# Edge-filtered message passing followed by two masked graph attention layers

A Trainium2 kernel in raw Bass, and a series of changes to it. Each change is traced through the code, then its result is given.

The kernel first builds node messages from 100000 edges in groups of `G` edge columns, scatters edge counts into the DRAM tensor `edge_counts`, and layer-normalises the node result into `X1`. Two attention layers then run over `CH` = 7 blocks of `D` = 448 targets, each against `NT` = 25 tiles of 125 sources. PE forms scores in PSUM, DVE adds the logarithms of the counts from `C5` and writes them to a ring of `SLOTS` score tiles, and a running maximum is spread to `MB` and subtracted before ACT takes exponentials. PE then accumulates weighted values in `AO` (bank 4) and denominators in `DEN` (bank 5), DVE normalises, and PE projects into bank 4. Each engine has its own program, and named semaphores such as `scored`, `weighted_sums`, `projected` and `attended` order them.

## The inputs

The reference program's inputs, by name, type and shape:

~~~text
x: float32 [3125, 64]
src: int32 [100000]
dst: int32 [100000]
edge_attr_16: float32 [100000, 16]
L0_gnn_W_att: float32 [64, 16]
L0_gnn_W_i: float32 [64, 64]
L0_gnn_b_i: float32 [64]
L0_gnn_W_j: float32 [64, 64]
L0_gnn_b_j: float32 [64]
L0_gnn_W_v: float32 [64, 64]
L0_gnn_b_v: float32 [64]
L0_gnn_res_dense_W: float32 [3, 64, 64]
L0_gnn_res_dense_b: float32 [3, 64]
L0_gnn_res_res_W: float32 [3, 64, 64]
L0_gnn_res_res_b: float32 [3, 64]
L0_gnn_gate: float32 [64]
L1_gnn_l1_wq: float32 [64, 128]
L1_gnn_l1_bq: float32 [128]
L1_gnn_l1_wk: float32 [64, 128]
L1_gnn_l1_bk: float32 [128]
L1_gnn_l1_wv: float32 [64, 128]
L1_gnn_l1_bv: float32 [128]
L1_gnn_l1_ws: float32 [64, 64]
L1_gnn_l1_bs: float32 [64]
L1_gnn_l2_wq: float32 [64, 128]
L1_gnn_l2_bq: float32 [128]
L1_gnn_l2_wk: float32 [64, 128]
L1_gnn_l2_bk: float32 [128]
L1_gnn_l2_wv: float32 [64, 128]
L1_gnn_l2_bv: float32 [128]
L1_gnn_l2_ws: float32 [64, 64]
L1_gnn_l2_bs: float32 [64]
~~~

## The kernel

This version passes the check below. Parts that the changes do not touch are left out, as marked.

~~~python
from contextlib import ExitStack
import concourse.bass as bass
from concourse import mybir
N = 3125
E = 100000
F = 64
R = 16
P = 125
NT = N // P
G = 8
EP = 128
EJ = -(-E // (EP * 2 * G)) * 2 * G
NG = EJ // G
SHORT = E // EP
LONGS = E - EP * SHORT
TAILG = SHORT // G
assert SHORT + 1 <= EJ and TAILG == NG - 1 and LONGS % 16 == 0
HALF = (NT + 1) // 2
HC = HALF * P
LC = HC // 5
CH = 7
LOADS = 2 * 7 + 2
BLK = 4
MW = 112
D = BLK * MW
ND = CH * D
ON = ND // MW
QN = 5
QUINTS = NT // QN
SLOTS = 30
LEAD = 4
BANKS = 6
EMPTY = 2.0 ** -60
GAP_SCALE = 4.09
GAP_BIAS = -97.2
assert ND >= N and D <= 512 and MW <= P and SLOTS % QN == 0
FILLS = 50
FILL = -(-(N * ND + 2 * EP) // (128 * FILLS))
HI = 5
LO = N // HI
LOW = LO + 7
PIECES = 3
BEHIND = 4
KC = N // 2
KEY0 = KC * (ND + 1)
EARLIER = 4 * EP
SPLIT = P // 16 * 16
BIG = 1e30
FLOOR = -1e20
HEADS = 2
EXP_LN_SET = 6
ATT = CH * NT
def build(nc, x, src, dst, edge_attr, W_att, W_i, b_i, W_j, b_j, W_v, b_v, rd_W, rd_b, rr_W, rr_b, gate,
# ... lines 54 to 58 left out
    ALU = mybir.AluOpType
    ACT = mybir.ActivationFunctionType
    AX = mybir.AxisListType.X
    layers = [(wq1, bq1, wk1, bk1, wv1, bv1, ws1, bs1), (wq2, bq2, wk2, bk2, wv2, bv2, ws2, bs2)]
    xj_dram = nc.dram_tensor("xj_rows", [N, F], f32, kind="Internal").ap()
    cnt_dram = nc.dram_tensor("edge_counts", [128 * FILLS * FILL, 1], f32, kind="Internal").ap()
# ... lines 65 to 67 left out
    with ctx:
        ctx.enter_context(nc.allow_non_contiguous_dma(reason="short bias columns"))
        def sb(name, cols, dt=f32):
            return ctx.enter_context(nc.sbuf_tensor(name, [128, cols], dt))
        sems = {}
        def sem(name):
            if name not in sems:
                sems[name] = ctx.enter_context(nc.semaphore(name))
            return sems[name]
        T = sb("scores", SLOTS * HEADS * D)
        XH = sb("nodes_and_gaps", QN * D + ON * F)
        X1t, Ht = XH[:, 0:QN * D], XH[:, QN * D:QN * D + ON * F]
        SKt = sb("dense_weights", 9 * 128)
        hTt = sb("h_features", ND)
        qTt = sb("q_features", ND)
        kTt = sb("k_features", ND)
        Vt = sb("v_nodes", NT * HEADS * F)
        Rt = sb("running_max", HEADS * D)
        MBt = sb("max_of_targets", HEADS * D)
        CL = sb("counts_and_logs", 2 * QN * D)
        WL = sb("layer_weights", 128 + 128 + 128 + 64)
        BR = sb("bias_rows", 2 * 128 + 64)
        BC = sb("bias_columns", 18)
        ident = sb("identity", 128)
        identh = sb("identity16", 128, f16)
        small = sb("small", 224)
        halfc = sb("half_column", 1)
        kh = sb("keys16", 2 * G, f16)
        identk = sb("identity_scaled16", 128, f16)
        PS = ctx.enter_context(nc.psum_tensor("PS", [128, 8, 512], f32))
        def grid(t, a, off=0, b=None, parts=128):
            return t[0:parts, off:off + a * b].rearrange("p (a b) -> p a b", b=b)
        X = CL[0:P, 2000:2000 + (NT + 1) * F].rearrange("p (j h f) -> p j h f", h=2, f=F)
        X1 = X1t[0:P, 0:NT * F].rearrange("p (t f) -> p t f", f=F)
        H = Ht[0:P, 0:NT * F].rearrange("p (t f) -> p t f", f=F)
        BD = grid(SKt, 9, 0, 128)
        BDraw = grid(T, 9, 0, 128)
        xT2 = T[:, 25000:25000 + HC]
        M = kTt[:, 0:HC]
        Z = qTt[:, 0:HC]
        LG = Vt[:, 0:HC]
        XA = hTt[:, 0:HC]
        XJ = T[:, 1200:1200 + HC]
        XJn = grid(T, NT + 1, 3000, F, P)
        cfill = CL[:, 0:FILL]
        at = [5000]
        def take(n):
            at[0] += n
            return at[0] - n
        def taken(n):
            o = take(n)
            return T[:, o:o + n]
        def taken16(n, dt):
            return taken((n + 1) // 2).bitcast(dt)
# ... lines 122 to 149 left out
        def col(n):
            sc[0] += n
            assert sc[0] <= 192
            return small[:, sc[0] - n:sc[0]]
# ... lines 154 to 160 left out
        trash = col(2)
        srch, dsth = kh[:, 0:G], kh[:, G:2 * G]
        sums = [PS[0:P, b, 0:HI * F].rearrange("p (h f) -> p h f", h=HI) for b in range(HI)]
        AGG = X
        Ts = T[0:P, :].rearrange("p (s h d) -> p s h d", s=SLOTS, h=HEADS)
        RM, MB = (t[0:P, :].rearrange("p (h d) -> p h d", h=HEADS) for t in (Rt, MBt))
        C5 = [CL[0:P, r * QN * D:(r + 1) * QN * D].rearrange("p (t d) -> p t d", t=QN) for r in range(2)]
        qT, kT = qTt[:, :], kTt[:, :]
        V = Vt[0:P, :].rearrange("p (t h c) -> p t h c", t=NT, h=HEADS)
        mrow = small[0:MW, 192:192 + BLK * HEADS]
        G5 = [XH[0:P, r * QN * D // 2:(r + 1) * QN * D // 2].bitcast(bf16).rearrange("p (t d) -> p t d", t=QN) for r in range(2)]
        DN, AOn = SKt[:, 0:D], SKt[:, D:2 * D]
        rec = DN
# ... lines 174 to 178 left out
        O = Ht[0:MW, :].rearrange("p (t f) -> p t f", t=ON)
# ... lines 180 to 183 left out
        def rows_of(l):
            return slice(F * l, F * l + F)
        def wq_(l):
            return WL[rows_of(l), 0:128]
        def wk_(l):
            return WL[rows_of(l), 128:256]
        def wv_(l):
            return WL[rows_of(l), 256:384]
        def ws_(l):
            return WL[rows_of(l), 384:448]
        skip_and_ws = WL[:, 384:448]
        def h_(l, a, n):
            return hTt[rows_of(l), a:a + n]
        def by_vector(c, i):
            return c == CH - 1 and i % QN in (1, 3, 4)
# ... lines 199 to 211 left out
        AO, DEN = PS[:, 4, 0:D], PS[:, 5, 0:D]
        lin5 = PS[:, 0:5, 0:LC]
        def qk_bank(n):
            return PS[:, n % BANKS, 0:D]
        def product(stage, a):
            return PS[:, (5 * stage + a) % 8, 0:LC]
        def cols(v, a):
            return v[:, a * LC:(a + 1) * LC]
        def five(v):
            return v.rearrange("p (a b) -> p a b", a=5)
        def edge_parts(a):
            cut = LONGS * (SHORT + 1)
            return [(slice(0, LONGS), SHORT + 1, a[0:cut]), (slice(LONGS, EP), SHORT, a[cut:E])]
        def load_features(eng, g, u):
            for q, width, rows in edge_parts(edge_attr):
                v = rows.rearrange("(p j) r -> p (j r)", p=q.stop - q.start)
                n = G * R
                if isinstance(g, int) and g == TAILG:
                    n = (width - g * G) * R
                eng.dma_start(f8[u][q, 0:n], v[:, bass.ds(g * (G * R), n)]).then_inc(sem(f"f_loaded{u}"), 16)
        def load_weights(eng, h):
            eng.wait_ge(sem("bd_zeroed"), 1)
            q = slice(64 * h, 64 * h + 64)
            for i, w in enumerate((W_i, W_j, W_v)):
                eng.dma_start(BDraw[q, i, q], w).then_inc(sem("weights_loaded"), 16)
            for i, w in ((3, rd_W), (6, rr_W)):
                eng.dma_start(BDraw[q, i:i + 3, q], w.rearrange("k g f -> g k f")).then_inc(sem("weights_loaded"), 16)
            for i, b in enumerate((b_i, b_j, b_v, gate)):
                eng.dma_start(BC[q, i:i + 1], b.rearrange("(f o) -> f o", o=1)).then_inc(sem("weights_loaded"), 16)
            for i, b in ((4, rd_b), (7, rr_b)):
                eng.dma_start(BC[q, i:i + 3], b.rearrange("k f -> f k")).then_inc(sem("weights_loaded"), 16)
        block = ctx.enter_context(nc.Block())
        @block.sync
        def _(sp):
            xv = x.rearrange("(t p) f -> p t f", p=P)
            for q in (slice(0, SPLIT), slice(SPLIT, P)):
                sp.dma_start(X[q, :, 0, :], xv[q, 0:HALF, :]).then_inc(sem("x_loaded"), 16)
                sp.dma_start(X[q, 0:NT - HALF, 1, :], xv[q, HALF:NT, :]).then_inc(sem("x_loaded"), 16)
            load_weights(sp, 0)
            sp.wait_ge(sem("edges_padded"), 2)
            for a, dest in ((src, src_i), (dst, dst_i)):
                for q, width, keys in edge_parts(a):
                    sp.dma_start(dest[q, 0:width], keys.rearrange("(p j) -> p j", p=q.stop - q.start)
                                 ).then_inc(sem("edges_loaded"), 16)
            sp.dma_start(Watt, W_att).then_inc(sem("watt_loaded"), 16)
            for u in range(2):
                load_features(sp, u, u)
            sp.wait_ge(sem("fills_set"), 1)
            for a in range(FILLS):
                sp.dma_start(cnt_fills[:, a, :], cfill).then_inc(sem("counts_cleared"), 16)
            for l, (wq, bq, wk, bk, wv, bv, ws, bs) in enumerate(layers):
                for w, dest in ((wq, wq_(l)), (wk, wk_(l)), (wv, wv_(l)), (ws, ws_(l))):
                    sp.dma_start(dest, w).then_inc(sem("layer_weights"), 16)
                for b, i in ((bq, 12 + l), (bk, 14 + l)):
                    sp.dma_start(BC[:, i:i + 1], b.rearrange("(f o) -> f o", o=1)).then_inc(sem("layer_weights"), 16)
                sp.dma_start(BR[:, 128 * l:128 * l + 128], bv.rearrange("(o f) -> o f", o=1).to_broadcast([128, 128])).then_inc(sem("layer_weights"), 16)
            sp.dma_start(BC[F:128, 16:17], layers[0][7].rearrange("(f o) -> f o", o=1)).then_inc(sem("layer_weights"), 16)
            sp.dma_start(BR[:, 256:320], layers[1][7].rearrange("(o f) -> o f", o=1).to_broadcast([128, F])).then_inc(sem("layer_weights"), 16)
            sp.wait_ge(sem("count_added"), 16 * EJ)
            def load(k):
                c, g = k // QUINTS % CH, k % QUINTS
                if k >= 2:
                    sp.wait_ge(sem("scored"), QN * (k - 1))
                for q in (slice(0, SPLIT), slice(SPLIT, P)):
                    sp.dma_start(C5[k % 2][q], cnt_rows[q, g * QN:(g + 1) * QN, c * D:(c + 1) * D]).then_inc(sem(f"count_loaded{k % 2}"), 16)
            sp.wait_ge(sem("sum_blocks"), 1)
            for k in range(2 * CH * QUINTS):
                load(k)
            sp.wait_ge(sem("result_ready"), 1)
            full = N // MW
            sp.dma_start(out[0:full * MW, :].rearrange("(t p) f -> p t f", p=MW), O[:, 0:full, :]).then_inc(sem("stored"), 16)
            sp.dma_start(out[full * MW:N, :], O[0:N - full * MW, full, :]).then_inc(sem("stored"), 16)
            sp.wait_ge(sem("stored"), 32)
        @block.gpsimd
        def _(pool):
# ... lines 287 to 298 left out
            nc.gpsimd.affine_select(out=low, in_=low, compare_op=ALU.is_gt, fill=1.0, base=EP,
                                    pattern=[[-1, 3 * EP]], channel_multiplier=1).then_inc(sem("low_ready"), 1)
            nc.gpsimd.iota(trash_i, pattern=[[EP, 2]], base=N * ND, channel_multiplier=1).then_inc(sem("trash_iota"), 1)
            def settled():
                pool.sem_inc(sem("pool_waited"), 1)
            def gather(g, u, s):
                pool.indirect_dma_start(gx[u][:, s * F:(s + 1) * F], None, xj_dram,
                                        bass.IndirectOffsetOnAxis(ap=dcur[u][:, s:s + 1], axis=0)
                                        ).then_inc(sem(f"gathered{u}"), 16)
            def scatter(h, s, index, value):
                if s % 2 == 0:
                    pool.wait_ge(sem("count_added"), 16 * G * h + 16 * s)
                    settled()
                pool.indirect_dma_start(cnt_dram, bass.IndirectOffsetOnAxis(ap=index[:, s:s + 1], axis=0),
                                        value[:, s:s + 1], None, compute_op=ALU.add
                                        ).then_inc(sem("count_added"), 16)
            def group(g, u, scatters):
                pool.wait_ge(sem("targets_staged"), g + 1)
                if scatters:
                    pool.wait_ge(sem("counts_staged"), 2 * (g - BEHIND) + 2)
                settled()
                for s in range(0, G, 2):
                    if scatters:
                        for e in range(2):
                            scatter(g - BEHIND, s + e, cidx[u], cnt[u])
                    for e in range(2):
                        gather(g, u, s + e)
            pool.wait_ge(sem("xj_stored"), 32)
            for g in range(BEHIND):
                group(g, g % 2, False)
# ... lines 329 to 344 left out
        def _(act):
            ssp_n, lin_n = [0], [0]
            def load_exp_ln():
                act.add_instruction(mybir.InstLoadActFuncSet(name=nc.get_next_instruction_name(), engine=mybir.EngineType.Activation, act_func_set_id=EXP_LN_SET, ins=[], outs=[]))
            load_exp_ln()
            load_weights(act, 1)
            def ssp(z):
                k = ssp_n[0]
                ssp_n[0] += 1
                act.wait_ge(sem("ssp_done"), k)
                nc.scalar.activation(LG, z, ACT.Abs).then_inc(sem("ssp_abs"), 1)
                act.wait_ge(sem("ssp_abs"), k + 1)
                nc.scalar.activation(LG, LG, ACT.Exp, scale=-1.0).then_inc(sem("ssp_exp"), 1)
                act.wait_ge(sem("ssp_exp"), k + 1)
                nc.scalar.activation(LG, LG, ACT.Ln, scale=0.5, bias=halfc[:, :]).then_inc(sem("ssp_ln"), 1)
            def lin_bias(b):
                lin_n[0] += 1
                act.wait_ge(sem("lin_done"), lin_n[0])
                act.wait_ge(sem("ssp_done"), ssp_n[0])
                nc.scalar.activation(five(Z), lin5, ACT.Identity, bias=BC[:, b:b + 1]).then_inc(sem("lin_used"), 1)
                act.wait_ge(sem("lin_used"), lin_n[0])
# ... lines 366 to 393 left out
            def copy_fT(g):
                act.wait_ge(sem("fT_in_psum"), g + 1)
                act.wait_ge(sem("g_in_psum"), g)
                nc.scalar.activation(fT, PS[:, 7, 0:EP], ACT.Copy).then_inc(sem("fT_copied"), 1)
            def edge_group(g, last):
                act.wait_ge(sem("messages"), g + 1)
                nc.scalar.activation(pieces[:, 0, :], msg, ACT.Copy).then_inc(sem("piece1"), 1)
                act.wait_ge(sem("left1"), g + 1)
                nc.scalar.activation(pieces[:, 1, :], left, ACT.Copy).then_inc(sem("piece2"), 1)
                if not last:
                    copy_fT(g + 1)
# ... lines 405 to 417 left out
            for k in range(4):
                for a in range(5):
# ... lines 420 to 426 left out
                    act.wait_ge(sem("block_abs"), n + 1)
                    nc.scalar.activation(cols(LG, a), cols(LG, a), ACT.Exp, scale=-1.0).then_inc(sem("block_exp"), 1)
                    act.wait_ge(sem("block_exp"), n + 1)
                    nc.scalar.activation(cols(LG, a), cols(LG, a), ACT.Ln, scale=0.5, bias=halfc[:, :]).then_inc(sem("block_ln"), 1)
            act.wait_ge(sem("y_in_psum"), 1)
            for h in range(2):
                nc.scalar.activation(H[:, HALF * h:HALF * h + 12, :].rearrange("p (a b) f -> p a b f", a=3),
                                     PS[0:P, 0:3, :].rearrange("p a (b h f) -> p a b h f", h=2, f=F)[:, :, :, h, :],
                                     ACT.Copy).then_inc(sem("y_nodes"), 1)
            nc.scalar.activation(H[:, 12, :], PS[0:P, 3, 0:F], ACT.Copy).then_inc(sem("y_nodes"), 1)
            def ln_act(k, rows, squares, var):
                act.wait_ge(sem("ln_centered"), k + 1)
                nc.scalar.activation(squares, rows, ACT.Square).then_inc(sem("ln_squared"), 1)
                act.wait_ge(sem("ln_var"), k + 1)
                nc.scalar.activation(var, var, ACT.Sqrt).then_inc(sem("ln_std"), 1)
            ln_act(0, H, lnsq, lnvar)
            load_exp_ln()
            for b in range(7):
                n = min(4, NT - 4 * b)
                act.wait_ge(sem("h_block"), b + 1)
                nc.scalar.activation(hTt[0:F, 4 * b * P:(4 * b + n) * P], PS[0:F, b, 0:n * P], ACT.Copy
                                     ).then_inc(sem("hT_copied"), 1)
            def logs(k):
                act.wait_ge(sem(f"count_loaded{k % 2}"), 32 * (k // 2 + 1))
                nc.scalar.activation(C5[k % 2], C5[k % 2], ACT.Ln, scale=2.0).then_inc(sem("logged"), 1)
                act.wait_ge(sem("logged"), k + 1)
                if k >= 2:
                    act.wait_ge(sem("scores_in_psum"), QN * (k - 1))
                nc.scalar.activation(G5[k % 2], C5[k % 2], ACT.Exp, scale=-GAP_SCALE, bias=BC[0:P, 17:18]).then_inc(sem("gaps_ready"), 1)
            act.wait_ge(sem("gap_bias_set"), 1)
            for l in range(2):
                act.wait_ge(sem("bias_scaled"), 1)
                for c in range(CH):
                    act.wait_ge(sem("qk_in_psum"), 2 * (CH * l + c) + 2)
                    nc.scalar.activation(qT[:, c * D:(c + 1) * D], qk_bank(2 * c + 1), ACT.Identity, scale=0.125, bias=BC[:, 12 + l:13 + l]
                                         ).then_inc(sem("q_copied"), 1)
                if l == 0:
                    for k in range(2):
                        logs(k)
                def spread(c):
                    act.wait_ge(sem("max_in_psum"), l * CH + c + 1)
                    nc.scalar.activation(MB, PS[0:P, 6:8, 0:D], ACT.Copy).then_inc(sem("max_spread"), 1)
                def exps(c, i):
                    act.wait_ge(sem("shifted_by_vector" if by_vector(c, i) else "shifted"), shifts[l, c, i])
                    t = Ts[:, (l * ATT + c * NT + i) % SLOTS]
                    nc.scalar.activation(t, t, ACT.Exp).then_inc(sem("weighed"), 1)
                def copy_sums(c):
                    act.wait_ge(sem("weighted_sums"), l * ATT + (c + 1) * NT)
                    nc.scalar.activation(DN, DEN, ACT.Copy).then_inc(sem("sums_out"), 1)
                def next_h(c):
                    act.wait_ge(sem("projected"), l * CH + c + 1)
                    nc.scalar.activation(h_(1, c * D, D), PS[F:128, 4, 0:D], ACT.Identity, bias=BC[F:128, 16:17]).then_inc(sem("attended"), 1)
                for c in range(CH + 1):
                    if c:
                        spread(c - 1)
                    for i in range(NT):
                        if c:
                            exps(c - 1, i)
                        if l == 0 and c >= 2 and i == 0:
                            next_h(c - 2)
                        k = QUINTS * (l * CH + c) + i // QN + 2
                        if c < CH and i % QN == 2 and k < 2 * CH * QUINTS:
                            logs(k)
                    if c:
                        copy_sums(c - 1)
                if l == 0:
                    next_h(CH - 1)
            ln_act(1, O, osq, ovar)
        @block.vector
        def _(dve):
            ssp_n, lin_n = [0], [0]
            def ssp(z, dest):
                ssp_n[0] += 1
                dve.wait_ge(sem("ssp_ln"), ssp_n[0])
                nc.vector.scalar_tensor_tensor(dest, z, 0.0, LG, ALU.max, ALU.add).then_inc(sem("ssp_done"), 1)
            chain = [0]
            def link(ins):
                chain[0] += 1
                ins.then_inc(sem("vector_chain"), 1)
                dve.wait_ge(sem("vector_chain"), chain[0])
            nc.vector.memset(BC[:, 17:18], GAP_BIAS).then_inc(sem("gap_bias_set"), 1)
            nc.vector.memset(halfc[:, :], 0.5).then_inc(sem("half_set"), 1)
            nc.vector.memset(X[:, HALF - 1, 1, :], 0.0).then_inc(sem("pad_zeroed"), 1)
            dve.wait_ge(sem("ident_ready"), 1)
            nc.vector.tensor_copy(identh[:, :], ident[:, :]).then_inc(sem("ident16_ready"), 1)
            nc.vector.tensor_scalar(identk[:, :], ident[:, :], float(ND), None, ALU.mult).then_inc(sem("ident16_ready"), 1)
            for k in range(HI):
                nc.vector.memset(hi_k[:, k, :], float(k)).then_inc(sem("hi_numbers"), 1)
# ... lines 515 to 520 left out
            def prepare_edges():
                dve.wait_ge(sem("edges_loaded"), 64)
                nc.vector.tensor_scalar(srch_all, src_i, float(-KC), None, ALU.add).then_inc(sem("edges_ready"), 1)
                nc.vector.tensor_scalar(dsth_all, dst_i, float(-KC), None, ALU.add).then_inc(sem("edges_ready"), 1)
                nc.vector.tensor_copy(dstf_all, dst_i).then_inc(sem("vector_chain"), 1)
                chain[0] += 1
                link(nc.vector.tensor_copy(srcf_all, src_i))
                nc.vector.scalar_tensor_tensor(key_all, srcf_all, float(ND), dstf_all, ALU.mult, ALU.add).then_inc(sem("vector_chain"), 1)
                chain[0] += 1
                link(nc.vector.tensor_scalar(hi_all, srcf_all, float(LO), None, ALU.is_ge))
                for k in range(2, HI + 1):
                    link(nc.vector.scalar_tensor_tensor(hi_all, srcf_all, float(k * LO), hi_all, ALU.is_ge, ALU.add))
                nc.vector.scalar_tensor_tensor(lo_all, hi_all, float(-LO), srcf_all, ALU.mult, ALU.add).then_inc(sem("edges_ready"), 1)
                for e in range(2):
                    link(nc.vector.tensor_scalar(trash_all[:, e:EJ:2], key_all[:, e:EJ:2], -1.0, trash[:, e:e + 1], ALU.mult, ALU.add))
                nc.vector.tensor_scalar(key_all, key_all, float(-KEY0), None, ALU.add).then_inc(sem("edges_ready"), 1)
                dve.wait_ge(sem("edges_ready"), 4)
            def stage_targets(g, u):
                nc.vector.tensor_copy(dcur[u], dst_i[:, bass.ds(g * G, G)]).then_inc(sem("targets_staged"), 1)
            def stage_counts(h, u, first):
                if not first:
                    dve.wait_ge(sem("count_added"), 16 * G * (h - 1))
                nc.vector.tensor_copy(cidx[u], cidx_all[:, bass.ds(h * G, G)]).then_inc(sem("counts_staged"), 1)
                nc.vector.tensor_copy(cnt[u], cnt_all[:, bass.ds(h * G, G)]).then_inc(sem("counts_staged"), 1)
            def stage_keys(g):
                dve.wait_ge(sem("keys_in_psum"), 2 * g)
                nc.vector.tensor_copy(srch, srch_all[:, bass.ds(g * G, G)]).then_inc(sem("keys_staged"), 1)
                nc.vector.tensor_copy(dsth, dsth_all[:, bass.ds(g * G, G)]).then_inc(sem("keys_staged"), 1)
                nc.vector.tensor_copy(keyc, key_all[:, bass.ds(g * G, G)]).then_inc(sem("key_columns"), 1)
            def dedupe(g):
# ... lines 551 to 562 left out
                dve.wait_ge(sem("moved"), g + 1)
                nc.vector.scalar_tensor_tensor(cidx_all[:, sl], key_all[:, sl], float(KEY0), moved, ALU.add, ALU.add).then_inc(sem("indexed"), 1)
            def match_low(g, s, first):
                if not first:
                    dve.wait_ge(sem("tile_summed"), G * (g - 1) + s + 1)
                nc.vector.tensor_scalar(onehot[:, s, :], iota_h, los[:, s:s + 1], None, ALU.is_equal).then_inc(sem("low_matched"), 1)
            def compute(g, u, k, first, counts, last):
                sl = bass.ds(g * G, G)
# ... lines 571 to 607 left out
            def edge_group(g, u, k, first=False, counts=None, last=False, end=False):
                if not end:
                    stage_keys(g + 1)
                compute(g, u, k, first, counts, last)
                if not end:
                    dedupe(g + 1)
# ... lines 614 to 651 left out
            for a in range(5):
                dve.wait_ge(sem("block_ln"), 15 + a + 1)
                nc.vector.scalar_tensor_tensor(cols(XA, a), cols(M, a), 0.0, cols(LG, a), ALU.max, ALU.add).then_inc(sem("block_ssp"), 1)
            for a in range(5):
                dve.wait_ge(sem("product_done"), 30 + a + 1)
                nc.vector.scalar_tensor_tensor(cols(Z, a), cols(xT2, a), BC[:, 3:4], product(6, a), ALU.mult, ALU.add
                                               ).then_inc(sem("gated"), 1)
            for a in range(5):
                dve.wait_ge(sem("gated"), a + 1)
                nc.vector.scalar_tensor_tensor(cols(Z, a), cols(Z, a), BC[:, 2:3], cols(xT2, a), ALU.add, ALU.add
                                               ).then_inc(sem("y_ready"), 1)
            def layernorm(k, rows, total, squares, var, dest):
                over = list(rows.shape)
                link(nc.vector.tensor_reduce(total, rows, AX, ALU.add))
                link(nc.vector.tensor_scalar(total, total, 1.0 / F, None, ALU.mult))
                nc.vector.tensor_tensor(rows, rows, total.unsqueeze(2).to_broadcast(over), ALU.subtract).then_inc(sem("ln_centered"), 1)
                dve.wait_ge(sem("ln_squared"), k + 1)
                link(nc.vector.tensor_reduce(var, squares, AX, ALU.add))
                nc.vector.tensor_scalar(var, var, 1.0 / F, 1e-5, ALU.mult, ALU.add).then_inc(sem("ln_var"), 1)
                dve.wait_ge(sem("ln_std"), k + 1)
                link(nc.vector.reciprocal(var, var))
                return nc.vector.tensor_tensor(dest, rows, var.unsqueeze(2).to_broadcast(over), ALU.mult)
            dve.wait_ge(sem("y_nodes"), 3)
            layernorm(0, H, lnsum, lnsq, lnvar, X1).then_inc(sem("h_ready"), 1)
            nc.vector.memset(hTt[0:F, N:ND], 0.0).then_inc(sem("hT_cleared"), 1)
            dve.wait_ge(sem("layer_weights"), 16 * LOADS)
            nc.vector.tensor_scalar(BC[:, 12:14], BC[:, 12:14], 0.125, None, ALU.mult).then_inc(sem("bias_scaled"), 1)
            link(nc.vector.memset(head_of, 0.0))
            for g in range(4):
                nc.vector.memset(head_of[32 * g:32 * g + 1, g % 2 * F:g % 2 * F + F], 1.0).then_inc(sem("patterns_set"), 1)
            for h in range(HEADS):
                q = slice(F * h, F * h + F)
                nc.vector.tensor_scalar(halves[q, :], ident[q, q], 0.5, None, ALU.mult).then_inc(sem("patterns_set"), 1)
            nc.vector.memset(ones, 1.0).then_inc(sem("patterns_set"), 1)
            nc.vector.tensor_scalar(minus[:, :], ident[:, :], -1.0, None, ALU.mult).then_inc(sem("patterns_set"), 1)
            for l in range(2):
                if l:
                    dve.wait_ge(sem("projected"), CH)
                    nc.vector.tensor_copy(WL[0:F, 384:448], ident[0:F, 0:F]).then_inc(sem("skip_set"), 1)
                for c in range(CH):
                    dve.wait_ge(sem("qk_in_psum"), 2 * (CH * l + c) + 1)
                    nc.vector.tensor_scalar(kT[:, c * D:(c + 1) * D], qk_bank(2 * c), BC[:, 14 + l:15 + l], None, ALU.add).then_inc(sem("k_copied"), 1)
                bv = BR[0:P, 128 * l:128 * l + 128]
                for b in range(7):
                    n = min(4, NT - 4 * b)
                    dve.wait_ge(sem("v_in_psum"), 7 * l + b + 1)
                    nc.vector.tensor_tensor(V[:, 4 * b:4 * b + n].rearrange("p t h c -> p t (h c)"),
                                            PS[0:P, 6 + b % 2, 0:n * 128].rearrange("p (t c) -> p t c", t=n),
                                            bv.unsqueeze(1).to_broadcast([P, n, 128]), ALU.add).then_inc(sem("v_copied"), 1)
                def score(c, i):
                    n = l * ATT + c * NT + i
                    k = n // QN
                    dve.wait_ge(sem("logged"), k + 1)
                    if n >= SLOTS:
                        dve.wait_ge(sem("weighted_sums"), n - SLOTS + 1)
                    dve.wait_ge(sem("scores_in_psum"), n + 1)
                    nc.vector.tensor_tensor(Ts[:, n % SLOTS], score_slot[n % 2],
                                            C5[k % 2][:, i % QN].unsqueeze(1).to_broadcast([P, HEADS, D]), ALU.add).then_inc(sem("scored"), 1)
                def running(c, i):
                    n = l * ATT + c * NT + i
                    done = (l * CH + c) * (NT - 1) + i - 1
                    dve.wait_ge(sem("scored"), n + 1)
                    if i > 1:
                        dve.wait_ge(sem("max_run"), done)
                    nc.vector.tensor_tensor(RM, RM if i > 1 else Ts[:, (n - 1) % SLOTS], Ts[:, n % SLOTS], ALU.max).then_inc(sem("max_run"), 1)
                def column_max(c):
                    dve.wait_ge(sem("max_moved"), l * CH + c + 1)
                    nc.vector.tensor_reduce(mrow.rearrange("p (h b) -> p h b", h=HEADS),
                                            PS[0:MW, 6:8, 0:BLK * P].rearrange("p h (b c) -> p h b c", b=BLK), AX, ALU.max
                                            ).then_inc(sem("max_reduced"), 1)
                    dve.wait_ge(sem("max_reduced"), l * CH + c + 1)
                    nc.vector.tensor_scalar(mrow, mrow, FLOOR, None, ALU.max).then_inc(sem("max_ready"), 1)
                def shift(c, i):
                    dve.wait_ge(sem("max_spread"), l * CH + c + 1)
                    t = Ts[:, (l * ATT + c * NT + i) % SLOTS]
                    nc.vector.tensor_tensor(t, t, MB, ALU.subtract).then_inc(sem("shifted_by_vector"), 1)
                def normalize(c):
                    dve.wait_ge(sem("sums_spread"), l * CH + c + 1)
                    link(nc.vector.tensor_scalar(rec, DEN, 1e-16, None, ALU.add))
                    link(nc.vector.reciprocal(rec, rec))
                    nc.vector.tensor_tensor(AOn, AO, rec, ALU.mult).then_inc(sem("normalized"), 1)
                def outputs(c):
                    dve.wait_ge(sem("projected"), l * CH + c + 1)
                    nc.vector.tensor_tensor(O[:, BLK * c:BLK * c + BLK, :], PS[0:MW, 4, 0:BLK * F].rearrange("p (t f) -> p t f", t=BLK),
                                            BR[0:MW, 256:320].unsqueeze(1).to_broadcast([MW, BLK, F]), ALU.add).then_inc(sem("attended"), 1)
                for c in range(CH + 1):
                    for i in range(NT):
                        if c < CH:
                            score(c, i)
                        if c and i == 1:
                            column_max(c - 1)
                        if c >= 2 and i == 2:
                            normalize(c - 2)
                        if c >= 2 and i == LEAD - 1 and l:
                            outputs(c - 2)
                        if c < CH and i >= 2:
                            running(c, i - 1)
                        if c < CH and i == NT - 1:
                            running(c, i)
                        if c and by_vector(c - 1, i):
                            shift(c - 1, i)
                normalize(CH - 1)
                if l:
                    outputs(CH - 1)
            dve.wait_ge(sem("attended"), 2 * CH)
            layernorm(1, O, osum, osq, ovar, O).then_inc(sem("result_ready"), 1)
        @block.tensor
        def _(pe):
            lin_n = [0]
            def lin(w, v):
                pe.wait_ge(sem("lin_used"), lin_n[0])
                lin_n[0] += 1
                for a in range(5):
                    ins = nc.tensor.matmul(PS[:, a, 0:LC], BD[:, w, :], v[:, a * LC:(a + 1) * LC], start=True, stop=True)
                ins.then_inc(sem("lin_done"), 1)
# ... lines 767 to 769 left out
            def to_features(a, name):
                for j in range(HALF):
                    ins = nc.tensor.transpose(block_at[j], a[:, j, :, :].rearrange("p h f -> p (h f)"), ident[0:P, 0:P])
                ins.then_inc(sem(name), 1)
            def to_nodes(a, name):
                for j in range(HALF):
                    ins = nc.tensor.transpose(node_at[j], a[:, j * P:(j + 1) * P], ident[:, :])
                ins.then_inc(sem(name), 1)
# ... lines 778 to 794 left out
            def match_keys(g, b):
                pe.wait_ge(sem("keys_staged"), 2 * g + 2)
                pe.wait_ge(sem("matched"), G * g + 4 * b)
                for s in range(4 * b, 4 * b + 4):
                    o = (s - 4 * b) * EP
                    nc.tensor.matmul(PS[:, 5, o:o + EP], srch[:, s:s + 1].to_broadcast([EP, EP]), identk[:, :], start=True, stop=False)
                    ins = nc.tensor.matmul(PS[:, 5, o:o + EP], dsth[:, s:s + 1].to_broadcast([EP, EP]), identh[:, :], start=False, stop=True)
                ins.then_inc(sem("keys_in_psum"), 1)
            def turn_features(g, u, k):
                pe.wait_ge(sem(f"f_loaded{u}"), 32 * (k + 1))
                pe.wait_ge(sem("fT_copied"), g)
                nc.tensor.transpose(PS[:, 7, 0:EP], f8[u], ident[:, :]).then_inc(sem("fT_in_psum"), 1)
            def filters(g):
                pe.wait_ge(sem("fT_copied"), g + 1)
                pe.wait_ge(sem("messages"), g)
                nc.tensor.matmul(PS[:, 6, :], fT, Wblk, start=True, stop=True).then_inc(sem("g_in_psum"), 1)
            def sum_tile(g, s, first):
                pe.wait_ge(sem("low_matched"), G * g + s + 1)
                pe.wait_ge(sem("tile_spread"), HI * (G * g + s + 1))
                for b in range(HI):
                    for i in range(PIECES):
                        ins = nc.tensor.matmul(PS[:, b, 0:HI * F], onehot[:, s, b * P:b * P + 128], spread[:, s, i].rearrange("p h f -> p (h f)"),
                                               start=first and s == 0 and i == 0, stop=False, skip_group_check=True)
                ins.then_inc(sem("tile_summed"), 1)
# ... lines 819 to 852 left out
            for a in range(5):
                pe.wait_ge(sem("block_ssp"), 15 + a + 1)
                nc.tensor.matmul(product(6, a), BD[:, 2, :], cols(XA, a), start=True, stop=True).then_inc(sem("product_done"), 1)
            pe.wait_ge(sem("y_ready"), 5)
            to_nodes(Z, "y_in_psum")
            pe.wait_ge(sem("layer_weights"), 16 * LOADS)
# ... lines 859 to 866 left out
            for l in range(2):
                if l:
                    pe.wait_ge(sem("attended"), CH)
                for c in range(CH):
                    for j, (w, copied) in enumerate(((wk_(l), "k_copied"), (wq_(l), "q_copied"))):
# ... lines 872 to 884 left out
                def scores(c, i):
                    n = l * ATT + c * NT + i
                    if n >= 2:
                        pe.wait_ge(sem("scored"), n - 1)
                    if i % QN == 0:
                        pe.wait_ge(sem("gaps_ready"), n // QN + 1)
                    for h in range(HEADS):
                        nc.tensor.matmul(score_slot[n % 2][:, h, :], minus[0:P, 0:P], G5[n // QN % 2][:, i % QN, :], start=True, stop=False)
                    for h in range(HEADS):
                        q = slice(F * h, F * h + F)
                        ins = nc.tensor.matmul(score_slot[n % 2][:, h, :], kT[q, i * P:(i + 1) * P], qT[q, c * D:(c + 1) * D], start=False, stop=True)
                    ins.then_inc(sem("scores_in_psum"), 1)
                def move_max(c):
                    pe.wait_ge(sem("max_run"), (l * CH + c + 1) * (NT - 1))
                    for q in range(BLK * HEADS):
                        ins = nc.tensor.transpose(PS[0:MW, 6 + q // BLK, q % BLK * P:(q % BLK + 1) * P], Rt[0:P, q * MW:(q + 1) * MW], ident[0:P, 0:P])
                    ins.then_inc(sem("max_moved"), 1)
                def spread_max(c):
                    pe.wait_ge(sem("max_ready"), l * CH + c + 1)
                    for q in range(BLK * HEADS):
                        ins = nc.tensor.matmul(PS[0:P, 6 + q // BLK, q % BLK * MW:(q % BLK + 1) * MW], mrow[:, q:q + 1].to_broadcast([MW, P]),
                                               ident[0:MW, 0:MW], start=True, stop=True)
                    ins.then_inc(sem("max_in_psum"), 1)
                def weighted(c, i):
                    n = l * ATT + c * NT + i
                    pe.wait_ge(sem("weighed"), n + 1)
                    if i == 0 and c:
                        pe.wait_ge(sem("attended"), l * CH + c)
                    for h in range(HEADS):
                        nc.tensor.matmul(AO[F * h:F * h + F, :], V[:, i, h, :], Ts[:, n % SLOTS, h, :],
                                         start=i == 0, stop=i == NT - 1, skip_group_check=True)
                    if i % 2 == 0 and i < NT - 1:
                        return
                    for e in range(i - i % 2, i + 1):
                        for h in range(HEADS):
                            g = 2 * (e % 2) + h
                            ins = nc.tensor.matmul(DEN[32 * g:32 * g + 32, :], ones, Ts[:, (n - i + e) % SLOTS, h, :],
                                                   start=e < 2, stop=e >= NT - 2, skip_group_check=True)
                    ins.then_inc(sem("weighted_sums"), 1 + i % 2)
                def spread_sums(c):
                    pe.wait_ge(sem("sums_out"), l * CH + c + 1)
                    nc.tensor.matmul(DEN, head_of, DN, start=True, stop=True).then_inc(sem("sums_spread"), 1)
                def project(c):
                    pe.wait_ge(sem("normalized"), l * CH + c + 1)
                    if l == 1:
                        pe.wait_ge(sem("skip_set"), 1)
                    if l == 0:
                        nc.tensor.matmul(PS[F:128, 4, 0:D], halves, AOn, start=True, stop=False)
                        nc.tensor.matmul(PS[F:128, 4, 0:D], ws_(0), h_(0, c * D, D), start=False, stop=True).then_inc(sem("projected"), 1)
                        return
                    for q in range(BLK):
                        to, a = PS[0:MW, 4, q * F:(q + 1) * F], c * D + q * MW
                        nc.tensor.matmul(to, AOn[:, q * MW:(q + 1) * MW], halves, start=True, stop=False)
                        ins = nc.tensor.matmul(to, hTt[:, a:a + MW], skip_and_ws, start=False, stop=True)
                    ins.then_inc(sem("projected"), 1)
                for c in range(CH + 1):
                    for i in range(LEAD):
                        if c < CH:
                            scores(c, i)
                        if c and i == 1:
                            move_max(c - 1)
                        if c and i == 3:
                            spread_max(c - 1)
                    if c >= 2:
                        project(c - 2)
                    for i in range(NT):
                        if c:
                            weighted(c - 1, i)
                        if c < CH and i + LEAD < NT:
                            scores(c, i + LEAD)
                    if c:
                        spread_sums(c - 1)
                project(CH - 1)
_INS = ['x', 'src', 'dst', 'edge_attr_16', 'L0_gnn_W_att', 'L0_gnn_W_i', 'L0_gnn_b_i', 'L0_gnn_W_j', 'L0_gnn_b_j', 'L0_gnn_W_v', 'L0_gnn_b_v', 'L0_gnn_res_dense_W', 'L0_gnn_res_dense_b', 'L0_gnn_res_res_W', 'L0_gnn_res_res_b', 'L0_gnn_gate', 'L1_gnn_l1_wq', 'L1_gnn_l1_bq', 'L1_gnn_l1_wk', 'L1_gnn_l1_bk', 'L1_gnn_l1_wv', 'L1_gnn_l1_bv', 'L1_gnn_l1_ws', 'L1_gnn_l1_bs', 'L1_gnn_l2_wq', 'L1_gnn_l2_bq', 'L1_gnn_l2_wk', 'L1_gnn_l2_bk', 'L1_gnn_l2_wv', 'L1_gnn_l2_bv', 'L1_gnn_l2_ws', 'L1_gnn_l2_bs']
_OUTS = [((3125, 64), 'float32')]
def kernel(**inputs):
    import numpy as _np
# ... lines 962 to 966 left out
    for name in _INS:
        a = _np.ascontiguousarray(inputs[name])
        arrays[f"in_{name}_dram"] = a
        args.append(nc.dram_tensor(f"in_{name}_dram", a.shape, _mybir.dt.from_np(a.dtype), kind="ExternalInput").ap())
    for i, (shape, dtype) in enumerate(_OUTS):
        dt = _mybir.dt.from_np(_np.dtype(dtype))
        args.append(nc.dram_tensor(f"out_{i}_dram", shape, dt, kind="ExternalOutput").ap())
# ... lines 974 to 977 left out
~~~

## The check

Each version is built for the chip and then run in the instruction-level simulator with its race detector on. The run must end, and the outputs must be finite and agree with the reference within bounds. A version can fail by a data race (a PSUM bank conflict among them), a semaphore race, a deadlock, NaN or inf, wrong values, a read of memory that it has not written, or a refusal by the build. The simulator fills memory that was never written with NaN and refuses most reads of bytes that still belong to an earlier tile.

## Change 1, to the kernel above

~~~diff
--- before.py
+++ after.py
@@ -27,14 +27,16 @@
 ON = ND // MW
 QN = 5
 QUINTS = NT // QN
-SLOTS = 30
+SLOTS = 28
+CBUFS = 3
 LEAD = 4
 BANKS = 6
 EMPTY = 2.0 ** -60
 GAP_SCALE = 4.09
 GAP_BIAS = -97.2
-assert ND >= N and D <= 512 and MW <= P and SLOTS % QN == 0
+assert ND >= N and D <= 512 and MW <= P
 FILLS = 50
+EARLY_FILLS = 8
 FILL = -(-(N * ND + 2 * EP) // (128 * FILLS))
 HI = 5
 LO = N // HI
@@ -84,7 +86,7 @@
         Vt = sb("v_nodes", NT * HEADS * F)
         Rt = sb("running_max", HEADS * D)
         MBt = sb("max_of_targets", HEADS * D)
-        CL = sb("counts_and_logs", 2 * QN * D)
+        CL = sb("counts_and_logs", CBUFS * QN * D)
         WL = sb("layer_weights", 128 + 128 + 128 + 64)
         BR = sb("bias_rows", 2 * 128 + 64)
         BC = sb("bias_columns", 18)
@@ -102,7 +104,7 @@
         H = Ht[0:P, 0:NT * F].rearrange("p (t f) -> p t f", f=F)
         BD = grid(SKt, 9, 0, 128)
         BDraw = grid(T, 9, 0, 128)
-        xT2 = T[:, 25000:25000 + HC]
+        xT2 = CL[:, 4600:4600 + HC]
         M = kTt[:, 0:HC]
         Z = qTt[:, 0:HC]
         LG = Vt[:, 0:HC]
@@ -164,7 +166,7 @@
         AGG = X
         Ts = T[0:P, :].rearrange("p (s h d) -> p s h d", s=SLOTS, h=HEADS)
         RM, MB = (t[0:P, :].rearrange("p (h d) -> p h d", h=HEADS) for t in (Rt, MBt))
-        C5 = [CL[0:P, r * QN * D:(r + 1) * QN * D].rearrange("p (t d) -> p t d", t=QN) for r in range(2)]
+        C5 = [CL[0:P, r * QN * D:(r + 1) * QN * D].rearrange("p (t d) -> p t d", t=QN) for r in range(CBUFS)]
         qT, kT = qTt[:, :], kTt[:, :]
         V = Vt[0:P, :].rearrange("p (t h c) -> p t h c", t=NT, h=HEADS)
         mrow = small[0:MW, 192:192 + BLK * HEADS]
@@ -258,6 +260,8 @@
                 load_features(sp, u, u)
             sp.wait_ge(sem("fills_set"), 1)
             for a in range(FILLS):
+                if a == EARLY_FILLS:
+                    sp.wait_ge(sem("xj_stored"), 32)
                 sp.dma_start(cnt_fills[:, a, :], cfill).then_inc(sem("counts_cleared"), 16)
             for l, (wq, bq, wk, bk, wv, bv, ws, bs) in enumerate(layers):
                 for w, dest in ((wq, wq_(l)), (wk, wk_(l)), (wv, wv_(l)), (ws, ws_(l))):
@@ -270,10 +274,12 @@
             sp.wait_ge(sem("count_added"), 16 * EJ)
             def load(k):
                 c, g = k // QUINTS % CH, k % QUINTS
-                if k >= 2:
-                    sp.wait_ge(sem("scored"), QN * (k - 1))
+                if k == CBUFS - 1:
+                    sp.wait_ge(sem("y_ready"), 5)
+                if k >= CBUFS:
+                    sp.wait_ge(sem("scored"), QN * (k - CBUFS + 1))
                 for q in (slice(0, SPLIT), slice(SPLIT, P)):
-                    sp.dma_start(C5[k % 2][q], cnt_rows[q, g * QN:(g + 1) * QN, c * D:(c + 1) * D]).then_inc(sem(f"count_loaded{k % 2}"), 16)
+                    sp.dma_start(C5[k % CBUFS][q], cnt_rows[q, g * QN:(g + 1) * QN, c * D:(c + 1) * D]).then_inc(sem(f"count_loaded{k % CBUFS}"), 16)
             sp.wait_ge(sem("sum_blocks"), 1)
             for k in range(2 * CH * QUINTS):
                 load(k)
@@ -447,12 +453,12 @@
                 nc.scalar.activation(hTt[0:F, 4 * b * P:(4 * b + n) * P], PS[0:F, b, 0:n * P], ACT.Copy
                                      ).then_inc(sem("hT_copied"), 1)
             def logs(k):
-                act.wait_ge(sem(f"count_loaded{k % 2}"), 32 * (k // 2 + 1))
-                nc.scalar.activation(C5[k % 2], C5[k % 2], ACT.Ln, scale=2.0).then_inc(sem("logged"), 1)
+                act.wait_ge(sem(f"count_loaded{k % CBUFS}"), 32 * (k // CBUFS + 1))
+                nc.scalar.activation(C5[k % CBUFS], C5[k % CBUFS], ACT.Ln, scale=2.0).then_inc(sem("logged"), 1)
                 act.wait_ge(sem("logged"), k + 1)
                 if k >= 2:
                     act.wait_ge(sem("scores_in_psum"), QN * (k - 1))
-                nc.scalar.activation(G5[k % 2], C5[k % 2], ACT.Exp, scale=-GAP_SCALE, bias=BC[0:P, 17:18]).then_inc(sem("gaps_ready"), 1)
+                nc.scalar.activation(G5[k % 2], C5[k % CBUFS], ACT.Exp, scale=-GAP_SCALE, bias=BC[0:P, 17:18]).then_inc(sem("gaps_ready"), 1)
             act.wait_ge(sem("gap_bias_set"), 1)
             for l in range(2):
                 act.wait_ge(sem("bias_scaled"), 1)
@@ -706,7 +712,7 @@
                         dve.wait_ge(sem("weighted_sums"), n - SLOTS + 1)
                     dve.wait_ge(sem("scores_in_psum"), n + 1)
                     nc.vector.tensor_tensor(Ts[:, n % SLOTS], score_slot[n % 2],
-                                            C5[k % 2][:, i % QN].unsqueeze(1).to_broadcast([P, HEADS, D]), ALU.add).then_inc(sem("scored"), 1)
+                                            C5[k % CBUFS][:, i % QN].unsqueeze(1).to_broadcast([P, HEADS, D]), ALU.add).then_inc(sem("scored"), 1)
                 def running(c, i):
                     n = l * ATT + c * NT + i
                     done = (l * CH + c) * (NT - 1) + i - 1
~~~

The change cuts SLOTS to 28, gives C5 a third buffer through CBUFS, moves xT2 into CL, and holds the later count fills until xj_stored. Two things are to be checked: whether every count of weighted_sums that score awaits can arrive before DVE reaches outputs(c - 2) when l is 1, and whether xT2 is fully read before load writes C5[2].

With `SLOTS = 28`, `score` for index n awaits `weighted_sums` at n - 27, where n is `l * ATT + c * NT + i`. For l = 1, c = 2, i = 3, n is 228 and the count is 201. Layer 0 and block 0 of layer 1 supply 200. The next increment comes from `weighted(1, 1)`.

On PE, `weighted(1, 0)` comes before it, behind `pe.wait_ge(sem("attended"), l * CH + c)`, which is 8. The seven calls of `next_h` in layer 0 leave `attended` at 7. The eighth increment is `outputs(0)` on DVE, called at c = 2, `i == LEAD - 1`, which is i = 3, below `score(c, i)` in the same step. DVE stands in `score(2, 3)` for 201, PE stands before `weighted(1, 0)` for 8, and each needs the other first.

`xT2` fills columns 4600 to 6224 of `CL`, inside `C5[2]` at 4480 to 6719. `load(2)` awaits `y_ready` at 5, raised by the last five DVE instructions that read `cols(xT2, a)`. That place holds, but the circle in layer 1 stops every engine.

Verdict: it deadlocks.

Result: the version deadlocked.

~~~text
DeadlockException: Deadlock detected!
simulate(): machine quiescent with 59 timeline(s) still parked — deadlock:
  core 0 I-1000: parked on DeviceAcquire { device: Engine { engine: Pool, component: WAIT_STAGE }, role: OTHER, parts: DeviceParts { mask: 65535, mode: 0 } }
  core 0 I-1001: parked on DeviceAcquire { device: Engine { engine: Pool, component: WAIT_STAGE }, role: OTHER, parts: DeviceParts { mask: 65535, mode: 0 } }
  core 0 I-1002: parked on DeviceAcquire { device: Engine { engine: Pool, component: WAIT_STAGE }, role: OTHER, parts: DeviceParts { mask: 65535, mode: 0 } }
  core 0 I-1003: parked on DeviceAcquire { device: Engine { engine: Pool, component: WAIT_STAGE }, role: OTHER, parts: DeviceParts { mask: 65535, mode: 0 } }
[cut]
~~~

## Change 2, to the kernel above

~~~diff
--- before.py
+++ after.py
@@ -27,14 +27,16 @@
 ON = ND // MW
 QN = 5
 QUINTS = NT // QN
-SLOTS = 30
+SLOTS = 28
+CBUFS = 3
 LEAD = 4
 BANKS = 6
 EMPTY = 2.0 ** -60
 GAP_SCALE = 4.09
 GAP_BIAS = -97.2
-assert ND >= N and D <= 512 and MW <= P and SLOTS % QN == 0
+assert ND >= N and D <= 512 and MW <= P
 FILLS = 50
+EARLY_FILLS = 8
 FILL = -(-(N * ND + 2 * EP) // (128 * FILLS))
 HI = 5
 LO = N // HI
@@ -84,7 +86,7 @@
         Vt = sb("v_nodes", NT * HEADS * F)
         Rt = sb("running_max", HEADS * D)
         MBt = sb("max_of_targets", HEADS * D)
-        CL = sb("counts_and_logs", 2 * QN * D)
+        CL = sb("counts_and_logs", CBUFS * QN * D)
         WL = sb("layer_weights", 128 + 128 + 128 + 64)
         BR = sb("bias_rows", 2 * 128 + 64)
         BC = sb("bias_columns", 18)
@@ -102,7 +104,7 @@
         H = Ht[0:P, 0:NT * F].rearrange("p (t f) -> p t f", f=F)
         BD = grid(SKt, 9, 0, 128)
         BDraw = grid(T, 9, 0, 128)
-        xT2 = T[:, 25000:25000 + HC]
+        xT2 = CL[:, 4600:4600 + HC]
         M = kTt[:, 0:HC]
         Z = qTt[:, 0:HC]
         LG = Vt[:, 0:HC]
@@ -164,7 +166,7 @@
         AGG = X
         Ts = T[0:P, :].rearrange("p (s h d) -> p s h d", s=SLOTS, h=HEADS)
         RM, MB = (t[0:P, :].rearrange("p (h d) -> p h d", h=HEADS) for t in (Rt, MBt))
-        C5 = [CL[0:P, r * QN * D:(r + 1) * QN * D].rearrange("p (t d) -> p t d", t=QN) for r in range(2)]
+        C5 = [CL[0:P, r * QN * D:(r + 1) * QN * D].rearrange("p (t d) -> p t d", t=QN) for r in range(CBUFS)]
         qT, kT = qTt[:, :], kTt[:, :]
         V = Vt[0:P, :].rearrange("p (t h c) -> p t h c", t=NT, h=HEADS)
         mrow = small[0:MW, 192:192 + BLK * HEADS]
@@ -258,6 +260,8 @@
                 load_features(sp, u, u)
             sp.wait_ge(sem("fills_set"), 1)
             for a in range(FILLS):
+                if a == EARLY_FILLS:
+                    sp.wait_ge(sem("xj_stored"), 32)
                 sp.dma_start(cnt_fills[:, a, :], cfill).then_inc(sem("counts_cleared"), 16)
             for l, (wq, bq, wk, bk, wv, bv, ws, bs) in enumerate(layers):
                 for w, dest in ((wq, wq_(l)), (wk, wk_(l)), (wv, wv_(l)), (ws, ws_(l))):
@@ -270,10 +274,12 @@
             sp.wait_ge(sem("count_added"), 16 * EJ)
             def load(k):
                 c, g = k // QUINTS % CH, k % QUINTS
-                if k >= 2:
-                    sp.wait_ge(sem("scored"), QN * (k - 1))
+                if k == CBUFS - 1:
+                    sp.wait_ge(sem("y_ready"), 5)
+                if k >= CBUFS:
+                    sp.wait_ge(sem("scored"), QN * (k - CBUFS + 1))
                 for q in (slice(0, SPLIT), slice(SPLIT, P)):
-                    sp.dma_start(C5[k % 2][q], cnt_rows[q, g * QN:(g + 1) * QN, c * D:(c + 1) * D]).then_inc(sem(f"count_loaded{k % 2}"), 16)
+                    sp.dma_start(C5[k % CBUFS][q], cnt_rows[q, g * QN:(g + 1) * QN, c * D:(c + 1) * D]).then_inc(sem(f"count_loaded{k % CBUFS}"), 16)
             sp.wait_ge(sem("sum_blocks"), 1)
             for k in range(2 * CH * QUINTS):
                 load(k)
@@ -447,12 +453,12 @@
                 nc.scalar.activation(hTt[0:F, 4 * b * P:(4 * b + n) * P], PS[0:F, b, 0:n * P], ACT.Copy
                                      ).then_inc(sem("hT_copied"), 1)
             def logs(k):
-                act.wait_ge(sem(f"count_loaded{k % 2}"), 32 * (k // 2 + 1))
-                nc.scalar.activation(C5[k % 2], C5[k % 2], ACT.Ln, scale=2.0).then_inc(sem("logged"), 1)
+                act.wait_ge(sem(f"count_loaded{k % CBUFS}"), 32 * (k // CBUFS + 1))
+                nc.scalar.activation(C5[k % CBUFS], C5[k % CBUFS], ACT.Ln, scale=2.0).then_inc(sem("logged"), 1)
                 act.wait_ge(sem("logged"), k + 1)
                 if k >= 2:
                     act.wait_ge(sem("scores_in_psum"), QN * (k - 1))
-                nc.scalar.activation(G5[k % 2], C5[k % 2], ACT.Exp, scale=-GAP_SCALE, bias=BC[0:P, 17:18]).then_inc(sem("gaps_ready"), 1)
+                nc.scalar.activation(G5[k % 2], C5[k % CBUFS], ACT.Exp, scale=-GAP_SCALE, bias=BC[0:P, 17:18]).then_inc(sem("gaps_ready"), 1)
             act.wait_ge(sem("gap_bias_set"), 1)
             for l in range(2):
                 act.wait_ge(sem("bias_scaled"), 1)
@@ -706,7 +712,7 @@
                         dve.wait_ge(sem("weighted_sums"), n - SLOTS + 1)
                     dve.wait_ge(sem("scores_in_psum"), n + 1)
                     nc.vector.tensor_tensor(Ts[:, n % SLOTS], score_slot[n % 2],
-                                            C5[k % 2][:, i % QN].unsqueeze(1).to_broadcast([P, HEADS, D]), ALU.add).then_inc(sem("scored"), 1)
+                                            C5[k % CBUFS][:, i % QN].unsqueeze(1).to_broadcast([P, HEADS, D]), ALU.add).then_inc(sem("scored"), 1)
                 def running(c, i):
                     n = l * ATT + c * NT + i
                     done = (l * CH + c) * (NT - 1) + i - 1
@@ -736,14 +742,14 @@
                                             BR[0:MW, 256:320].unsqueeze(1).to_broadcast([MW, BLK, F]), ALU.add).then_inc(sem("attended"), 1)
                 for c in range(CH + 1):
                     for i in range(NT):
+                        if c >= 2 and i == LEAD - 1 and l:
+                            outputs(c - 2)
                         if c < CH:
                             score(c, i)
                         if c and i == 1:
                             column_max(c - 1)
                         if c >= 2 and i == 2:
                             normalize(c - 2)
-                        if c >= 2 and i == LEAD - 1 and l:
-                            outputs(c - 2)
                         if c < CH and i >= 2:
                             running(c, i - 1)
                         if c < CH and i == NT - 1:
~~~

The change cuts SLOTS to 28, gives C5 three buffers, moves xT2 into CL, holds later fills until xj_stored, and calls outputs before score within a step. Two things are to be checked: whether xT2 and C5[2], which share columns of CL, are never live together, and whether attended from outputs(c - 2) can arrive before score(c, LEAD - 1) needs weighted_sums.

`HC` is 1625, so `xT2` takes columns 4600 to 6224 of `CL`, while `C5[2]` takes 4480 to 6719. `load(0)` and `load(1)` end at column 4479. `load(2)`, the first write of `C5[2]`, stands behind `sp.wait_ge(sem("y_ready"), 5)`. Those five increments belong to the DVE instructions that read `cols(xT2, a)`, and they follow the `gated` reads by count. The Trainium skill's page "DMA: Bandwidth & Descriptors" places such a wait on the issuing sequencer before dispatch, so the two are never live together.

In layer 1, `score(c, 3)` awaits 175 + 25c + 3 - 27, which is one past block c - 2 and comes from `weighted(c - 1, 1)`. `weighted(c - 1, 0)` needs `attended` at 7 + c - 1. DVE now calls `outputs(c - 2)` ahead of that score. It awaits `projected`; on PE, `project(c - 2)` follows `scores(c, 3)`, which needs `score(c, 1)`, then `spread_max(c - 1)`, which needs `column_max` from i = 1, and awaits `normalized` from i = 2. All three precede i = 3 on DVE, so the increment arrives. In layer 0 `next_h(c - 2)` supplies it from ACT.

Verdict: it passes the check.

Result: the version passed the check.

## Change 3, on top of change 2

~~~diff
--- before.py
+++ after.py
@@ -29,11 +29,12 @@
 QUINTS = NT // QN
 SLOTS = 28
 CBUFS = 3
-LEAD = 4
+LEAD = 3
 BANKS = 6
 EMPTY = 2.0 ** -60
 GAP_SCALE = 4.09
 GAP_BIAS = -97.2
+assert SLOTS == NT + LEAD
 assert ND >= N and D <= 512 and MW <= P
 FILLS = 50
 EARLY_FILLS = 8
@@ -89,7 +90,7 @@
         CL = sb("counts_and_logs", CBUFS * QN * D)
         WL = sb("layer_weights", 128 + 128 + 128 + 64)
         BR = sb("bias_rows", 2 * 128 + 64)
-        BC = sb("bias_columns", 18)
+        BC = sb("bias_columns", 19)
         ident = sb("identity", 128)
         identh = sb("identity16", 128, f16)
         small = sb("small", 224)
@@ -166,6 +167,7 @@
         AGG = X
         Ts = T[0:P, :].rearrange("p (s h d) -> p s h d", s=SLOTS, h=HEADS)
         RM, MB = (t[0:P, :].rearrange("p (h d) -> p h d", h=HEADS) for t in (Rt, MBt))
+        RP = PS[0:P, 6:8, 0:D]
         C5 = [CL[0:P, r * QN * D:(r + 1) * QN * D].rearrange("p (t d) -> p t d", t=QN) for r in range(CBUFS)]
         qT, kT = qTt[:, :], kTt[:, :]
         V = Vt[0:P, :].rearrange("p (t h c) -> p t h c", t=NT, h=HEADS)
@@ -459,7 +461,7 @@
                 if k >= 2:
                     act.wait_ge(sem("scores_in_psum"), QN * (k - 1))
                 nc.scalar.activation(G5[k % 2], C5[k % CBUFS], ACT.Exp, scale=-GAP_SCALE, bias=BC[0:P, 17:18]).then_inc(sem("gaps_ready"), 1)
-            act.wait_ge(sem("gap_bias_set"), 1)
+            act.wait_ge(sem("gap_bias_set"), 2)
             for l in range(2):
                 act.wait_ge(sem("bias_scaled"), 1)
                 for c in range(CH):
@@ -478,13 +480,11 @@
                     nc.scalar.activation(t, t, ACT.Exp).then_inc(sem("weighed"), 1)
                 def copy_sums(c):
                     act.wait_ge(sem("weighted_sums"), l * ATT + (c + 1) * NT)
-                    nc.scalar.activation(DN, DEN, ACT.Copy).then_inc(sem("sums_out"), 1)
+                    nc.scalar.activation(DN, DEN, ACT.Identity, bias=BC[:, 18:19]).then_inc(sem("sums_out"), 1)
                 def next_h(c):
                     act.wait_ge(sem("projected"), l * CH + c + 1)
                     nc.scalar.activation(h_(1, c * D, D), PS[F:128, 4, 0:D], ACT.Identity, bias=BC[F:128, 16:17]).then_inc(sem("attended"), 1)
                 for c in range(CH + 1):
-                    if c:
-                        spread(c - 1)
                     for i in range(NT):
                         if c:
                             exps(c - 1, i)
@@ -495,6 +495,8 @@
                             logs(k)
                     if c:
                         copy_sums(c - 1)
+                    if c < CH:
+                        spread(c)
                 if l == 0:
                     next_h(CH - 1)
             ln_act(1, O, osq, ovar)
@@ -511,6 +513,7 @@
                 ins.then_inc(sem("vector_chain"), 1)
                 dve.wait_ge(sem("vector_chain"), chain[0])
             nc.vector.memset(BC[:, 17:18], GAP_BIAS).then_inc(sem("gap_bias_set"), 1)
+            nc.vector.memset(BC[:, 18:19], 0.5e-16).then_inc(sem("gap_bias_set"), 1)
             nc.vector.memset(halfc[:, :], 0.5).then_inc(sem("half_set"), 1)
             nc.vector.memset(X[:, HALF - 1, 1, :], 0.0).then_inc(sem("pad_zeroed"), 1)
             dve.wait_ge(sem("ident_ready"), 1)
@@ -719,7 +722,10 @@
                     dve.wait_ge(sem("scored"), n + 1)
                     if i > 1:
                         dve.wait_ge(sem("max_run"), done)
-                    nc.vector.tensor_tensor(RM, RM if i > 1 else Ts[:, (n - 1) % SLOTS], Ts[:, n % SLOTS], ALU.max).then_inc(sem("max_run"), 1)
+                    if i == 1:
+                        dve.wait_ge(sem("max_spread"), l * CH + c)
+                    nc.vector.tensor_tensor(RM if i == NT - 1 else RP, RP if i > 1 else Ts[:, (n - 1) % SLOTS], Ts[:, n % SLOTS], ALU.max
+                                            ).then_inc(sem("max_run"), 1)
                 def column_max(c):
                     dve.wait_ge(sem("max_moved"), l * CH + c + 1)
                     nc.vector.tensor_reduce(mrow.rearrange("p (h b) -> p h b", h=HEADS),
@@ -733,27 +739,25 @@
                     nc.vector.tensor_tensor(t, t, MB, ALU.subtract).then_inc(sem("shifted_by_vector"), 1)
                 def normalize(c):
                     dve.wait_ge(sem("sums_spread"), l * CH + c + 1)
-                    link(nc.vector.tensor_scalar(rec, DEN, 1e-16, None, ALU.add))
-                    link(nc.vector.reciprocal(rec, rec))
+                    link(nc.vector.reciprocal(rec, DEN))
                     nc.vector.tensor_tensor(AOn, AO, rec, ALU.mult).then_inc(sem("normalized"), 1)
                 def outputs(c):
                     dve.wait_ge(sem("projected"), l * CH + c + 1)
                     nc.vector.tensor_tensor(O[:, BLK * c:BLK * c + BLK, :], PS[0:MW, 4, 0:BLK * F].rearrange("p (t f) -> p t f", t=BLK),
                                             BR[0:MW, 256:320].unsqueeze(1).to_broadcast([MW, BLK, F]), ALU.add).then_inc(sem("attended"), 1)
                 for c in range(CH + 1):
+                    if c >= 2:
+                        normalize(c - 2)
                     for i in range(NT):
-                        if c >= 2 and i == LEAD - 1 and l:
+                        if c >= 2 and i == LEAD and l:
                             outputs(c - 2)
                         if c < CH:
                             score(c, i)
-                        if c and i == 1:
-                            column_max(c - 1)
-                        if c >= 2 and i == 2:
-                            normalize(c - 2)
                         if c < CH and i >= 2:
                             running(c, i - 1)
                         if c < CH and i == NT - 1:
                             running(c, i)
+                            column_max(c)
                         if c and by_vector(c - 1, i):
                             shift(c - 1, i)
                 normalize(CH - 1)
@@ -947,10 +951,6 @@
                     for i in range(LEAD):
                         if c < CH:
                             scores(c, i)
-                        if c and i == 1:
-                            move_max(c - 1)
-                        if c and i == 3:
-                            spread_max(c - 1)
                     if c >= 2:
                         project(c - 2)
                     for i in range(NT):
@@ -958,6 +958,10 @@
                             weighted(c - 1, i)
                         if c < CH and i + LEAD < NT:
                             scores(c, i + LEAD)
+                        if c < CH and i == NT - 2:
+                            move_max(c)
+                    if c < CH:
+                        spread_max(c)
                     if c:
                         spread_sums(c - 1)
                 project(CH - 1)
~~~

The change sets LEAD to 3, keeps the running maximum in PSUM as RP, moves the maximum's spreading to its own block's end, and folds the epsilon into copy_sums. Two things are to be checked: whether RP, move_max and spread_max use banks 6 and 7 strictly in turn, and whether the reordered waits of all engines can be met with 28 SLOTS.

`running(c, 1)` awaits `max_spread` at `l * CH + c`, so ACT has copied the previous maximum out of banks 6 and 7. Steps 1 to 23 write `RP`, from step 2 on each after its predecessor's `max_run`; step 24 reads `RP` and writes `RM` in SBUF. `move_max(c)` awaits all 24 increments of the block, `column_max(c)` awaits `max_moved`, `spread_max(c)` awaits `max_ready`, and `spread(c)` awaits `max_in_psum`. The banks have one user at a time. `spread(c)` follows `exps(c - 1, 24)`, so old `MB` is no longer needed.

Let b be `l * CH + c`. After `weighted(c - 1, i)`, PE's `scores(c, i + 3)` needs `score(c, i + 1)`, which awaits `weighted_sums` at 25(b - 1) + i - 1, already supplied. `move_max(c)` at i = 23 needs `score(c, 24)`, hence 22 of block c - 1, given by `weighted(c - 1, 21)`. `outputs(c - 2)` precedes `score(c, 3)`; its `project(c - 2)` needs `normalize(c - 2)`, first in the iteration, and `score(c, 0)`.

Two memsets supply `gap_bias_set` at 2, and two `head_of` rows per head turn 0.5e-16 into 1e-16.

Verdict: it passes the check.

Result: the version passed the check.

## Change 4, on top of change 2

~~~diff
--- before.py
+++ after.py
@@ -260,8 +260,6 @@
                 load_features(sp, u, u)
             sp.wait_ge(sem("fills_set"), 1)
             for a in range(FILLS):
-                if a == EARLY_FILLS:
-                    sp.wait_ge(sem("xj_stored"), 32)
                 sp.dma_start(cnt_fills[:, a, :], cfill).then_inc(sem("counts_cleared"), 16)
             for l, (wq, bq, wk, bk, wv, bv, ws, bs) in enumerate(layers):
                 for w, dest in ((wq, wq_(l)), (wk, wk_(l)), (wv, wv_(l)), (ws, ws_(l))):
~~~

The change removes the sync queue's wait on xj_stored after the first EARLY_FILLS fills, so all FILLS transfers are issued once fills_set is reached. Two things are to be checked: whether cfill keeps its fill values in CL until every fill has read it, and whether no later access on any engine depends on the removed wait for its ordering.

`FILL` is 1532, so `cfill` is columns 0 to 1531 of `CL`. `X` takes 2000 to 3663 and `xT2` 4600 to 6224, so the work on them leaves `cfill` alone. `C5[0]`, columns 0 to 2239, does cover it, and `load(0)` writes there after `sp.wait_ge(sem("count_added"), 16 * EJ)`, which is 12544, and after `sum_blocks`. The removed wait stood in front of fill 8: it delayed a start and said nothing of an end. Fifty fills still add 800 to `counts_cleared`, and every count between a fill's end and `load(0)` in the version it starts from is untouched, so `cfill` stays whole.

The removed wait did put later sync transfers behind the store of `xj_rows`. The fills write `edge_counts`, another DRAM tensor. The layer loads write `WL`, `BR` and columns 12 to 16 of `BC`, while `load_weights` fills columns 0 to 9; the first kernel issues all these transfers without this wait and passes. Pool gathers only after its own `pool.wait_ge(sem("xj_stored"), 32)`, and its scatters, which raise `count_added` for `load(0)`, come later still. Dropping a wait closes no new circle.

Verdict: it passes the check.

Result: the version passed the check.
